# A change to a kernel

A Trainium2 kernel in raw Bass. Each change is traced through the code before it is run; then its result is given, and at the end why.

## The inputs

The reference program's inputs, by name, type and shape:

~~~text
x: float32 [16, 56, 128]
ctx_1024: float32 [16, 1500, 128]
mask_1x1xSxS2_ff0: float32 [1, 1, 56, 1500]
L0_attn_Wq: float32 [128, 128]
L0_attn_bq: float32 [128]
L0_attn_Wk: float32 [128, 128]
L0_attn_bk: float32 [128]
L0_attn_Wv: float32 [128, 128]
L0_attn_bv: float32 [128]
L0_attn_Wo: float32 [128, 128]
L0_attn_bo: float32 [128]
L0_attn_slopes: float32 [16]
L0_xattn_Wq: float32 [128, 128]
L0_xattn_bq: float32 [128]
L0_xattn_Wk: float32 [128, 128]
L0_xattn_bk: float32 [128]
L0_xattn_Wv: float32 [128, 128]
L0_xattn_bv: float32 [128]
L0_xattn_Wo: float32 [128, 128]
L0_xattn_bo: float32 [128]
L0_ffn_shared_w1: float32 [512, 128]
L0_ffn_shared_b1: float32 [512]
L0_ffn_shared_w2: float32 [128, 512]
L0_ffn_shared_b2: float32 [128]
L0_ffn_router_w: float32 [8, 128]
L0_ffn_router_b: float32 [8]
L0_ffn_spec_w1: float32 [8, 512, 128]
L0_ffn_spec_b1: float32 [8, 512]
L0_ffn_spec_w2: float32 [8, 128, 512]
L0_ffn_spec_b2: float32 [8, 128]
~~~

## The kernel

This version passes the check below. Parts that the changes do not touch are left out, as marked.

~~~python
from contextlib import ExitStack
import numpy as np
import concourse.bass as bass
from concourse import mybir
ALU = mybir.AluOpType
# ... lines 6 to 11 stand in the diff
B = 16
S = 56
TOK = B * S
NT = TOK // P
HALF = TOK // 2
H = 16
DH = P // H
PAIRS = H // 2
PQ = 2 * S
SK = 1500
KW = 125
KT = SK // KW
KC = 500
NKC = SK // KC
SKP = SK + 4
VC = DH + 1
VW = H * VC + 24
# ... lines 29 to 33 left out
SCALE = float(DH) ** -0.5
K_PART = (0, 1, 0, 1, 2, 0)
Q_PART = (0, 0, 1, 1, 0, 2)
ROWS = 16 * len(K_PART)
# ... lines 38 to 40 left out
    part = np.arange(P)
    eye = np.eye(P, dtype=np.float32)
# ... lines 43 to 52 left out
        tile, block = (h // 3, h % 3) if h < 12 else (h - 12, 3)
# ... lines 54 to 71 left out
BQ1, BK1, BV1, BQ2, BK2, BV2 = range(6)
ROW_BO1, ROW_BO2, ROW_RB, ROW_SL = 0, P, 2 * P, 2 * P + E
NROW = 2 * P + E + H
WQ1, WK1, WV1, WO1, WQ2, WK2, WV2, WO2 = range(8)
W1_AT, W2_AT, B1_AT = 0, F, 2 * F
NW = 2 * F + FC
def build(nc, x, x_t, ctx_t, mask, w_t, bias_cols, rows, router_t, experts, b2, constants, out):
    with ExitStack() as top:
        def sem(name):
            return top.enter_context(nc.semaphore(name))
        def tensors(stack):
            return lambda name, shape, dt=F32: stack.enter_context(nc.sbuf_tensor(name, shape, dt))
        sb = tensors(top)
        ps = top.enter_context(nc.psum_tensor("ps", [P, 8, 512], F32))
        const = sb("const", [P, NCONST])
        wts = sb("wts", [P, 8, P])
        bias = sb("bias", [P, 6])
        row = sb("row", [P, NROW])
        xn = sb("xn", [P, NT, P])
        xt = sb("xt", [P, TOK])
        att = sb("att", [P, TOK])
# ... lines 93 to 96 left out
        eye = c("eye")
        sel = c("sel").rearrange("p (k j m) -> p k j m", k=2, j=4)
        consts_in = sem("consts_in")
# ... lines 100 to 106 stand in the diff
        def self_attention():
            with ExitStack() as st:
                sa = tensors(st)
# ... lines 110 to 114 left out
                k_heads = [sa(f"k_heads_{u}", [P, 2, H, S]) for u in range(2)]
                sc = [sa(f"sc1_{u}", [P, H, S]) for u in range(2)]
                p_t = [sa(f"p_t_{u}", [PQ, PAIRS, P]) for u in range(2)]
# ... lines 118 to 124 stand in the diff
                alibi_ready = sem("alibi_ready")
                ones_ready = sem("ones_ready1")
# ... lines 127 to 129 left out
                v_ready = sem("v_ready1")
                scores_done = sem("scores_done1")
# ... lines 132 to 139 left out
                normed = sem("normed1")
                o_turned = sem("o_turned1")
                att_ready = sem("att_ready1")
# ... lines 143 to 155 left out
                def later(j, n):
                    return not isinstance(j, int) or j >= n
                with nc.Block() as block:
                    @block.sync
                    def _(sp):
                        sp.dma_start(xt[:, :], x_t).then_inc(x_in, 16)
                        sp.dma_start(wts[:, :, :], w_t).then_inc(x_in, 16)
                        sp.dma_start(bias[:, :], bias_cols).then_inc(x_in, 16)
# ... lines 164 to 169 stand in the diff
                    def _(pool):
# ... lines 171 to 176 stand in the diff
                            if later(j, 2):
                                pool.wait_ge(scores_done, j - 1)
# ... lines 179 to 186 left out
                            for b in range(2):
                                ks = k[:, bass.ds(j * PQ + b * S, S)]
                                nc.gpsimd.tensor_tensor(k_heads[u][:, b], ks.unsqueeze(1).to_broadcast([P, H, S]),
                                                        c("head").unsqueeze(2).to_broadcast([P, H, S]),
                                                        ALU.mult).then_inc(heads_ready, 1)
# ... lines 192 to 197 stand in the diff
                        for n, w in enumerate((WQ1, WK1)):
                            for a in range(2):
                                nc.tensor.matmul(ps[:, 2 * n + a, 0:HALF], wts[:, w, :],
                                                 xt[:, a * HALF:(a + 1) * HALF],
                                                 start=True, stop=True).then_inc(projected, 1)
# ... lines 203 to 212 stand in the diff
                                                        wts[:, WV1, :], start=True, stop=True)
                            last.then_inc(v_done, 1)
                            pe.wait_ge(heads_ready, 2 * j + 2)
                            if later(j, 2):
                                pe.wait_ge(scores_biased, j - 1)
                            for a in range(2):
                                for b in range(2):
                                    last = nc.tensor.matmul(
                                        ps[64 * b:64 * b + 64, 2 * u + a, 0:HALF], q_now[u][:, b, :],
# ... lines 222 to 228 stand in the diff
                            for p in range(PAIRS):
                                last = nc.tensor.transpose(
# ... lines 231 to 240 stand in the diff
                                        ps[64 * b:64 * b + 64, 7, 2 * VC * p:2 * VC * (p + 1)],
                                        p_t[u][:, p, 64 * b:64 * b + 64],
# ... lines 243 to 250 stand in the diff
                        def exp(j, u):
                            act.wait_ge(shifted, j + 1)
                            nc.scalar.activation(sc[u][:, :, :], sc[u][:, :, :], ACT.Exp).then_inc(exp_done, 1)
                        def copy(j, u):
                            act.wait_ge(turned, j + 1)
                            if later(j, 2):
# ... lines 257 to 266 stand in the diff
                                exp(j, u)
# ... lines 268 to 275 stand in the diff
                                                    bias[:, BQ1:BQ1 + 1], SCALE, ALU.add, ALU.mult)\
                                     .then_inc(qk_ready, 1)
                        for a in range(2):
# ... lines 279 to 284 stand in the diff
                        own = c("own").rearrange("p (h d) -> p h d", d=DH)
                        for u in range(2):
                            for b in range(2):
                                nc.vector.tensor_copy(v_own[u][:, b, :, DH:VC], own[0:PQ, :, 0:1])\
# ... lines 289 to 294 stand in the diff
                                dve.wait_ge(pv_done, j - 1)
                            for b in range(2):
                                last = nc.vector.tensor_tensor(
                                    v_own[u][:, b, :, 0:DH],
                                    ps[0:PQ, 6, b * P:(b + 1) * P].rearrange("p (h d) -> p h d", d=DH),
                                    own[0:PQ], ALU.mult)
                            last.then_inc(v_ready, 1)
                            dve.wait_ge(scores_done, j + 1)
                            if later(j, 2):
                                dve.wait_ge(turned, j - 1)
                            nc.vector.tensor_tensor(
                                sc[u][:, :, :].rearrange("p (a h) s -> p a (h s)", a=2),
                                ps[:, 2 * u:2 * u + 2, 0:HALF],
# ... lines 308 to 310 left out
                            nc.vector.tensor_reduce(row_max[u][:, :], sc[u][:, :, :], AX.X, ALU.max)\
                                     .then_inc(max_ready, 1)
                            dve.wait_ge(max_ready, j + 1)
# ... lines 314 to 333 stand in the diff
            stats, mv, rstd = named["stats"], named["mv"], named["rstd"]
            for t in range(NT):
# ... lines 336 to 343 left out
            for t in range(NT):
                nc.vector.tensor_scalar(target[:, t, :], y[:, t, :], mv[:, t, 0:1], rstd[:, t:t + 1],
                                        ALU.subtract, ALU.mult).then_inc(named["normal_ready"], 1)
# ... lines 347 to 350 left out
        def norm_names(tag, sx):
            named = {n: sem(f"{n}_{tag}") for n in
# ... lines 353 to 358 left out
        def project_and_norm(tag, w, bo_at):
            with ExitStack() as st:
# ... lines 361 to 367 left out
                with nc.Block() as block:
                    @block.gpsimd
                    def _(pool):
                        nc.gpsimd.tensor_tensor(xn[:, :, :], xn[:, :, :],
                                                row[:, bo_at:bo_at + P].unsqueeze(1).to_broadcast([P, NT, P]),
                                                ALU.add).then_inc(with_bias, 1)
                    @block.tensor
                    def _(pe):
                        for t in range(NT):
                            last = nc.tensor.matmul(ps[:, t // 4, (t % 4) * P:(t % 4 + 1) * P],
                                                    att[:, t * P:(t + 1) * P], wts[:, w, :],
                                                    start=True, stop=True)
                            if t in (3, NT - 1):
                                last.then_inc(product, 1)
                        for t in range(NT):
                            pe.wait_ge(named["normal_ready"], t + 1)
                            last = nc.tensor.transpose(ps[:, 2 + t // 4, (t % 4) * P:(t % 4 + 1) * P],
                                                       xn[:, t, :], eye)
                            if t in (3, NT - 1):
                                last.then_inc(turned, 1)
                    @block.scalar
                    def _(act):
                        deviation(act, named)
                        for n, (a, z) in enumerate(((0, 4), (4, NT))):
                            act.wait_ge(turned, n + 1)
                            nc.scalar.copy(xt[:, a * P:z * P], ps[:, 2 + n, 0:(z - a) * P]).then_inc(xt_ready, 1)
                    @block.vector
                    def _(dve):
                        dve.wait_ge(with_bias, 1)
                        for n, (a, z) in enumerate(((0, 4), (4, NT))):
                            dve.wait_ge(product, n + 1)
# ... lines 399 to 429 stand in the diff
                    values[u][0:KW, 4 * n:4 * n + 4, 0:H * VC].rearrange("p t (h e) -> p t h e", e=VC)[:, :, :, 0:DH],
                    ps[0:KW, bank, :].rearrange("p (t h d) -> p t h d", t=4, d=DH))
            def k_split(dve, u, n, bank, count, names):
                hi_ready, rest_ready, mid_ready, bank_read, parts_ready = names
                cols = slice(n * KC, (n + 1) * KC)
                nc.vector.tensor_scalar(k_part[u][:, 0, cols], ps[:, bank, 0:KC], bias[:, BK2:BK2 + 1], None,
                                        ALU.add).then_inc(hi_ready, 1)
                dve.wait_ge(hi_ready, count + 1)
                nc.vector.scalar_tensor_tensor(out=k_rest[:, :], in0=ps[:, bank, 0:KC],
                                               scalar=bias[:, BK2:BK2 + 1], in1=k_part[u][:, 0, cols],
                                               op0=ALU.add, op1=ALU.subtract).then_inc(rest_ready, 1)
                dve.wait_ge(rest_ready, count + 1)
                nc.vector.tensor_copy(k_part[u][:, 1, cols], k_rest[:, :]).then_inc(mid_ready, 1)
                dve.wait_ge(mid_ready, count + 1)
# ... lines 444 to 533 stand in the diff
                bank_read = sem("proj_bank_free")
# ... lines 535 to 538 left out
                v_ready = sem("values_ready")
# ... lines 540 to 545 left out
                scores_done = sem("scores_done2")
# ... lines 547 to 554 left out
                att_ready = sem("att_ready2")
# ... lines 556 to 563 left out
                with nc.Block() as block:
                    @block.sync
                    def _(sp):
                        def kstack(u):
# ... lines 568 to 587 stand in the diff
                                sp.wait_ge(scores_done, batch_scored)
                                kstack(u)
                        batches(sp, body)
                    @block.gpsimd
                    def _(pool):
                        def take(b, u):
# ... lines 594 to 604 stand in the diff
                            for p in range(PAIRS):
                                last = nc.tensor.matmul(
                                    ps[:, 2 * (t % 2) + p // 4, (p % 4) * PQ:(p % 4 + 1) * PQ],
                                    k_stack[u][:, p, t * KW:t * KW + P], q_now[u][:, p, :],
                                    start=True, stop=True)
                            last.then_inc(scores_done, 1)
# ... lines 611 to 622 left out
                        def unit(kind, u, n, m, bank):
                            pe.wait_ge(bank_read, m + 1)
                            last = (k_matmul if kind == "k" else v_matmul)(pe, u, n, bank)
# ... lines 626 to 632 stand in the diff
                            unit("v", 0, n, 6 + n, 6 + n % 2)
# ... lines 634 to 641 left out
                        def body(b, u, i, load, k_next, v_next):
                            for t in range(KT):
                                if t == 0:
                                    pe.wait_ge(v_ready, 3 * b + 3)
                                    pe.wait_ge(out_free, b + 1)
                                pe.wait_ge(exp_done, KT * b + t + 1)
# ... lines 648 to 658 left out
                                if v_next and t == 4:
                                    pe.wait_ge(out_free, b + 2)
                                    pe.wait_ge(terms_ready, b + 2)
                                    nc.tensor.matmul(ps[:, 5 - u, 256:256 + H], ones[:, :], terms[:, :],
# ... lines 663 to 669 stand in the diff
                        for kind in range(2):
# ... lines 671 to 678 left out
                    def _(act):
                        def body(b, u, i, load, k_next, v_next):
                            for t in range(KT):
                                if t == 0:
                                    act.wait_ge(shift_ready, b + 1)
                                act.wait_ge(scores_done, KT * b + t + 1)
                                act.wait_ge(probs_free, KT * b + t + 1)
                                s = 2 * (t % 2)
                                nc.scalar.activation(probs[t % 3][:, :, :], ps[:, s:s + 2, 0:HALF], ACT.Exp,
                                                     bias=shift[u][:, 0:1]).then_inc(exp_done, 1)
                        batches(act, body)
# ... lines 690 to 771 left out
            with nc.Block() as block:
                @block.vector
                def _(dve):
                    nc.vector.tensor_scalar(bad[:, 0:1], worst[:, :], GUARD, None, ALU.is_le).then_inc(bad_ready, 1)
                    nc.vector.tensor_scalar(bad[:, 1:2], mask_max[:, :], 0.0, None, ALU.is_equal)\
                             .then_inc(bad_ready, 1)
                    dve.wait_ge(counted, 1)
                    nc.vector.tensor_reduce(flag_f[:, :], ps[:, 0, 0:2], AX.X, ALU.min).then_inc(flag_ready, 1)
                    dve.wait_ge(flag_ready, 1)
                    nc.vector.tensor_scalar(flag[:, :], flag_f[:, :], P - 0.5, None, ALU.is_lt)\
                             .then_inc(flag_ready, 1)
                    dve.wait_ge(flag_ready, 2)
                @block.tensor
                def _(pe):
# ... lines 786 to 794 stand in the diff
                s_all = sg("s_all", [PQ, SK])
                p_t = sg("p_t_g", [KW, KT, PQ])
# ... lines 797 to 800 left out
                inv = sg("inv_g", [PQ, 1])
# ... lines 802 to 804 left out
                mask_in = sem("mask_in_g")
                ctx_g = sem("ctx_in_g")
                proj = sem("proj_done_g")
                k_hi, k_restr, k_mid, k_ready, v_ready = (sem(f"{n}_g") for n in
                                                          ("k_hi", "k_rest", "k_mid", "k_parts", "values"))
                stack_in = sem("kstack_in_g")
                scores_done = sem("scores_done_g")
# ... lines 812 to 826 left out
                with nc.Block() as block:
                    @block.sync
                    def _(sp):
                        sp.dma_start(mask_sb[:, :], mask).then_inc(mask_in, 16)
                        def body(b):
                            def held(value):
                                return value if isinstance(value, int) else sp.snap(value)
# ... lines 834 to 841 left out
                            for n, part in enumerate(K_PART):
                                sp.dma_start(k_stack[0][16 * n:16 * n + 16, :, :], k_part[0][:, part, :])\
                                  .then_inc(stack_in, 16)
# ... lines 845 to 851 left out
                        sp.wait_ge(stored, 16 * PAIRS * B)
                        sp.dma_start(att[:, :], scratch).then_inc(back_in, 16)
                    @block.gpsimd
                    def _(pool):
                        nc.gpsimd.memset(zero_total[:, :], 0.0).then_inc(zero_ready, 1)
                    @block.tensor
                    def _(pe):
                        def body(b):
                            pe.wait_ge(ctx_g, 16 * b + 16)
# ... lines 861 to 873 stand in the diff
                                if p or not isinstance(b, int):
# ... lines 875 to 880 left out
                                last.then_inc(scores_done, 1)
# ... lines 882 to 887 left out
                                pe.wait_ge(v_ready, 3 * b + 3)
# ... lines 889 to 900 left out
                    def _(act):
                        def body(b):
                            for p in range(PAIRS):
                                act.wait_ge(max_ready, PAIRS * b + p + 1)
                                nc.scalar.activation(s_all[:, :], s_all[:, :], ACT.Exp, bias=row_max[:, 0:1],
                                                     accum_out=total[:, 0:1]).then_inc(exp_done, 1)
                        body(0)
                        with act.Fori(1, B) as b:
                            body(b)
# ... lines 910 to 957 left out
        def feed_forward(w_exp):
            with ExitStack() as st:
# ... lines 960 to 987 left out
                with nc.Block() as block:
# ... lines 989 to 1079 left out
                    def _(dve):
# ... lines 1081 to 1140 left out
                        with dve.Fori(1, NE - 1) as e:
                            add(e)
                        add(NE - 1, last=True)
# ... lines 1144 to 1154 stand in the diff
            def _(sp):
                for r in range(3):
                    sp.dma_start(w_exp[r][:, :], experts[r]).then_inc(expert_in[r], 16)
# ... lines 1158 to 1186 left out
        "mask": np.tile(of(mask_1x1xSxS2_ff0).reshape(S, SK), (2, 1)),
# ... lines 1188 to 1198 left out
~~~

## The check

Each version is built for the chip and then run in the instruction-level simulator with its race detector on. The run must end, and the outputs must be finite and agree with the reference within bounds. A version can fail by a data race, a semaphore race, a deadlock, NaN or inf, wrong values, a read of memory that it has not written, or a refusal by the build. The simulator fills memory that was never written with NaN and refuses most reads of bytes that still belong to an earlier tile.

## Change 1, to the kernel above

~~~diff
--- before.py
+++ after.py
@@ -6,6 +6,7 @@
 ACT = mybir.ActivationFunctionType
 AX = mybir.AxisListType
 F32 = mybir.dt.float32
+F32R = mybir.dt.float32r
 BF16 = mybir.dt.bfloat16
 I32 = mybir.dt.int32
 P = 128
@@ -100,7 +101,28 @@
         x_in = sem("x_in")
         ctx_in = [sem("ctx_in_even"), sem("ctx_in_odd")]
         expert_in = [sem(f"expert_in_{i}") for i in range(3)]
-        ctx_buf = [sb(f"ctx_{u}", [P, SK]) for u in range(2)]
+        attention_memory, early_memory = top.enter_context(ExitStack()), top.enter_context(ExitStack())
+        sm, se = tensors(attention_memory), tensors(early_memory)
+        ctx_buf = [sm(f"ctx_{u}", [P, SK]) for u in range(2)]
+        ctx_part = [sm(f"ctx_part_{u}", [P, 2, SK], F32R) for u in range(2)]
+        wkv_part = sm("wkv_part", [P, 2, 2, P], F32R)
+        k_part = [sm(f"k_part_{u}", [P, 3, SKP], BF16) for u in range(2)]
+        values = [sm(f"values_{u}", [P, KT, VW]) for u in range(2)]
+        ones = sm("ones", [P, P])
+        worst = sm("worst", [P, 1])
+        mask_max = sm("mask_max", [P, 1])
+        q_max = sm("q_max", [P, B])
+        q_stack = sm("q_stack", [ROWS, PAIRS, B * PQ], BF16)
+        q_wide = se("q_wide", [P, 3, B, 2, S], BF16)
+        ctx_split = sem("ctx_split")
+        mask_in = sem("mask_in")
+        def split_r(eng, whole, hi, lo, done, count):
+            eng.tensor_copy(hi, whole).then_inc(done, 1)
+            eng.wait_ge(done, count + 1)
+            eng.tensor_tensor(lo, whole, hi.bitcast(F32), ALU.subtract).then_inc(done, 1)
+        def split_ctx(pool, b, u):
+            split_r(pool, ctx_buf[u][:, :], ctx_part[u][:, 0, :], ctx_part[u][:, 1, :], ctx_split, 2 * b)
+        PARTS = ((0, 0), (0, 1), (1, 0))
         def load_ctx(sp, b, u):
             sp.dma_start(ctx_buf[u][:, :], ctx_t[bass.ds(b, 1)].rearrange("a d k -> d (a k)"))\
               .then_inc(ctx_in[u], 16)
@@ -118,7 +140,11 @@
                 v_own = [sa(f"v_own_{u}", [PQ, 2, H, VC]) for u in range(2)]
                 row_max = [sa(f"row_max1_{u}", [P, H]) for u in range(2)]
                 inv = sa("inv1", [P, H])
-                o = sa("o1", [P, P])
+                o = [sa(f"o1_{u}", [P, P]) for u in range(2)]
+                mask_sb = sa("mask_rows", [PQ, SK])
+                pads = sem("pads_ready2")
+                wkv_split = sem("wkv_split")
+                mask_done = sem("mask_max_ready")
                 projected = sem("projected1")
                 qk_ready = sem("qk_ready1")
                 pads_zero = sem("pads_zero1")
@@ -164,6 +190,7 @@
                         sp.dma_start(const[:, :], constants).then_inc(consts_in, 16)
                         sp.dma_start(row[:, :], rows).then_inc(consts_in, 16)
                         sp.dma_start(xn[:, :, :], x.rearrange("(t p) d -> p t d", p=P)).then_inc(consts_in, 16)
+                        sp.dma_start(mask_sb[:, :], mask).then_inc(mask_in, 16)
                         load_ctx(sp, 0, 0)
                         load_ctx(sp, 1, 1)
                     @block.gpsimd
@@ -171,6 +198,8 @@
                         for u in range(2):
                             nc.gpsimd.memset(q_now[u][:, :, S:64], 0.0).then_inc(pads_zero, 1)
                         nc.gpsimd.memset(eps[:, :], EPS).then_inc(pads_zero, 1)
+                        nc.gpsimd.memset(q_wide[:, :, :, :, :].rearrange("p a b h s -> p (a b h s)"), 0.0)\
+                                 .then_inc(pads, 1)
                         pool.wait_ge(qk_ready, 4)
                         pool.wait_ge(consts_in, 48)
                         def front(j, u):
@@ -192,6 +221,20 @@
                         def back(j, u):
                             pass
                         sweep(front, back)(pool)
+                        for b in range(2):
+                            pool.wait_ge(ctx_in[b], 16)
+                            split_ctx(pool, b, b)
+                            if b == 0:
+                                for n in range(2):
+                                    split_r(pool, wts[:, WK2 + n, :], wkv_part[:, 0, n, :],
+                                            wkv_part[:, 1, n, :], wkv_split, 2 * n)
+                        for u in range(2):
+                            nc.gpsimd.memset(k_part[u][:, :, SK:SKP], 0.0).then_inc(pads, 1)
+                            nc.gpsimd.memset(values[u][:, :, H * VC:VW], 0.0).then_inc(pads, 1)
+                            nc.gpsimd.memset(values[u][:, :, 0:H * VC].rearrange("p t (h e) -> p t h e", e=VC)[:, :, :, DH:VC],
+                                             1.0).then_inc(pads, 1)
+                        nc.gpsimd.memset(ones[:, :], 1.0).then_inc(pads, 1)
+                        nc.gpsimd.memset(worst[:, :], 0.0).then_inc(pads, 1)
                     @block.tensor
                     def _(pe):
                         pe.wait_ge(x_in, 48)
@@ -203,10 +246,20 @@
                         pe.wait_ge(pads_zero, 3)
                         pe.wait_ge(consts_in, 48)
                         pe.wait_ge(qk_ready, 4)
+                        def turn_o(j, u):
+                            pe.wait_ge(normed, j + 1)
+                            pe.wait_ge(v_ready, n_pairs if isinstance(j, int) and j >= n_pairs - 2 else j + 3)
+                            if later(j, 1):
+                                pe.wait_ge(att_ready, j)
+                            nc.tensor.transpose(ps[:, 6, 256:384], o[u][:, :], eye).then_inc(o_turned, 1)
                         def front(j, u):
+                            if later(j, 1):
+                                turn_p(j - 1, 1 - u)
                             pe.wait_ge(staged, j + 1)
                             if later(j, 1):
                                 pe.wait_ge(v_ready, j)
+                            if later(j, 3):
+                                pe.wait_ge(att_ready, j - 2)
                             for b in range(2):
                                 last = nc.tensor.matmul(ps[0:PQ, 6, b * P:(b + 1) * P],
                                                         x_now[u][:, b].rearrange("p r s -> p (r s)"),
@@ -222,7 +275,9 @@
                                         k_heads[u][:, b, a * 8:a * 8 + 8, :].rearrange("p h s -> p (h s)"),
                                         start=True, stop=True)
                             last.then_inc(scores_done, 1)
-                        def back(j, u):
+                            if later(j, 2):
+                                turn_o(j - 2, u)
+                        def turn_p(j, u):
                             pe.wait_ge(exp_done, j + 1)
                             if later(j, 1):
                                 pe.wait_ge(p_t_ready, j)
@@ -231,10 +286,14 @@
                                     ps[0:PQ, 4 + p // 4, (p % 4) * P:(p % 4 + 1) * P],
                                     sc[u][:, 2 * p:2 * p + 2, :].rearrange("p h s -> p (h s)"), eye)
                             last.then_inc(turned, 1)
+                        def back(j, u):
+                            if isinstance(j, int) and j == n_pairs - 1:
+                                turn_p(j, u)
+                                turn_o(j - 1, 1 - u)
                             pe.wait_ge(p_t_ready, j + 1)
                             pe.wait_ge(v_ready, j + 1)
                             if later(j, 1):
-                                pe.wait_ge(att_ready, j)
+                                pe.wait_ge(normed, j)
                             for p in range(PAIRS):
                                 for b in range(2):
                                     last = nc.tensor.matmul(
@@ -243,8 +302,8 @@
                                         v_own[u][:, b, 2 * p:2 * p + 2, :].rearrange("p h e -> p (h e)"),
                                         start=True, stop=True)
                             last.then_inc(pv_done, 1)
-                            pe.wait_ge(normed, j + 1)
-                            nc.tensor.transpose(ps[:, 7, 256:384], o[:, :], eye).then_inc(o_turned, 1)
+                            if isinstance(j, int) and j == n_pairs - 1:
+                                turn_o(j, u)
                         sweep(front, back)(pe)
                     @block.scalar
                     def _(act):
@@ -257,10 +316,9 @@
                                 act.wait_ge(pv_done, j - 1)
                             nc.scalar.copy(p_t[u][:, :, :].rearrange("p (a n) m -> p a (n m)", a=2),
                                            ps[0:PQ, 4:6, :]).then_inc(p_t_ready, 1)
-                        exp(0, 0)
-                        exp(1, 1)
-                        copy(0, 0)
-                        copy(1, 1)
+                        for j in range(2):
+                            exp(j, j)
+                            copy(j, j)
                         with act.Fori(0, n_pairs // 2 - 1) as i:
                             for u in range(2):
                                 j = 2 * i + 2 + u
@@ -268,8 +326,8 @@
                                 copy(j, u)
                     @block.vector
                     def _(dve):
+                        nc.vector.memset(mask_max[:, :], 0.0).then_inc(mask_done, 1)
                         dve.wait_ge(x_in, 48)
-                        dve.wait_ge(consts_in, 48)
                         for a in range(2):
                             dve.wait_ge(projected, a + 1)
                             nc.vector.tensor_scalar(q[:, a * HALF:(a + 1) * HALF], ps[:, a, 0:HALF],
@@ -279,6 +337,7 @@
                             dve.wait_ge(projected, a + 3)
                             nc.vector.tensor_scalar(k[:, a * HALF:(a + 1) * HALF], ps[:, 2 + a, 0:HALF],
                                                     bias[:, BK1:BK1 + 1], None, ALU.add).then_inc(qk_ready, 1)
+                        dve.wait_ge(consts_in, 48)
                         nc.vector.tensor_tensor(alibi[:, :, :], c("dist").unsqueeze(1).to_broadcast([P, H, S]),
                                                 row[:, ROW_SL:ROW_SL + H].unsqueeze(2).to_broadcast([P, H, S]),
                                                 ALU.mult).then_inc(alibi_ready, 1)
@@ -289,6 +348,10 @@
                                          .then_inc(ones_ready, 1)
                         dve.wait_ge(ones_ready, 4)
                         dve.wait_ge(alibi_ready, 1)
+                        dve.wait_ge(mask_in, 16)
+                        dve.wait_ge(mask_done, 1)
+                        nc.vector.tensor_reduce(mask_max[0:PQ, :], mask_sb[:, :], AX.X, ALU.max,
+                                                apply_absolute_value=True).then_inc(mask_done, 1)
                         def front(j, u):
                             dve.wait_ge(v_done, j + 1)
                             if later(j, 2):
@@ -314,20 +377,27 @@
                             nc.vector.tensor_tensor(sc[u][:, :, :], sc[u][:, :, :],
                                                     row_max[u][:, :].unsqueeze(2).to_broadcast([P, H, S]),
                                                     ALU.subtract).then_inc(shifted, 1)
+                            if later(j, 2):
+                                keep(j - 2)
                         def back(j, u):
+                            if isinstance(j, int) and j == n_pairs - 1:
+                                keep(j - 1)
                             dve.wait_ge(pv_done, j + 1)
                             pv = ps[:, 7, 0:H * VC].rearrange("p (h e) -> p h e", e=VC)
                             nc.vector.reciprocal(inv[:, :].unsqueeze(2), pv[:, :, DH:VC]).then_inc(inv_ready, 1)
                             dve.wait_ge(inv_ready, j + 1)
-                            if later(j, 1):
-                                dve.wait_ge(o_turned, j)
-                            nc.vector.tensor_tensor(o[:, :].rearrange("p (h d) -> p h d", d=DH), pv[:, :, 0:DH],
+                            if later(j, 2):
+                                dve.wait_ge(o_turned, j - 1)
+                            nc.vector.tensor_tensor(o[u][:, :].rearrange("p (h d) -> p h d", d=DH), pv[:, :, 0:DH],
                                                     inv[:, :].unsqueeze(2).to_broadcast([P, H, DH]),
                                                     ALU.mult).then_inc(normed, 1)
+                            if isinstance(j, int) and j == n_pairs - 1:
+                                keep(j)
+                        def keep(j):
                             dve.wait_ge(o_turned, j + 1)
                             nc.vector.tensor_scalar(
                                 att[:, bass.ds(j * PQ, PQ)].rearrange("p (b s) -> p b s", b=2),
-                                ps[:, 7, 256:384].rearrange("p (b s) -> p b s", b=2)[:, :, 0:S],
+                                ps[:, 6, 256:384].rearrange("p (b s) -> p b s", b=2)[:, :, 0:S],
                                 bias[:, BV1:BV1 + 1], None, ALU.add).then_inc(att_ready, 1)
                         sweep(front, back)(dve)
         def normalise(dve, act_done, named, y, target):
@@ -399,31 +469,82 @@
                             nc.vector.tensor_tensor(y[:, a:z, :], ps[:, n, 0:(z - a) * P].rearrange("p (t d) -> p t d", d=P),
                                                     xn[:, a:z, :], ALU.add).then_inc(named["y_ready"], 1)
                         normalise(dve, None, named, y, xn)
+        def cross_queries():
+            with ExitStack() as st:
+                sq = tensors(st)
+                q = sq("q2", [P, TOK])
+                rest = sq("q_rest", [P, TOK])
+                q_part = sq("q_part", [P, 3, TOK], BF16)
+                projected = sem("projected2")
+                q_ready = sem("q_ready2")
+                hi_ready = sem("q_hi_ready")
+                rest_ready = sem("q_rest_ready")
+                mid_ready = sem("q_mid_ready")
+                lo_ready = sem("q_lo_ready")
+                spread_d = sem("q_spread_vector")
+                stack_in = sem("q_stack_in")
+                qmax_ready = sem("q_max_ready")
+                with nc.Block() as block:
+                    @block.sync
+                    def _(sp):
+                        sp.wait_ge(spread_d, 6)
+                        for n, part in enumerate(Q_PART):
+                            sp.dma_start(q_stack[16 * n:16 * n + 16, :, :],
+                                         q_wide[:, part].rearrange("p b h s -> p (b h s)")).then_inc(stack_in, 16)
+                        sp.wait_ge(stack_in, 16 * len(Q_PART))
+                    @block.tensor
+                    def _(pe):
+                        for a in range(2):
+                            nc.tensor.matmul(ps[:, a, 0:HALF], wts[:, WQ2, :], xt[:, a * HALF:(a + 1) * HALF],
+                                             start=True, stop=True).then_inc(projected, 1)
+                    @block.vector
+                    def _(dve):
+                        halves = [slice(a * HALF, (a + 1) * HALF) for a in range(2)]
+                        for a in range(2):
+                            dve.wait_ge(projected, a + 1)
+                            nc.vector.tensor_scalar(q[:, halves[a]], ps[:, a, 0:HALF], bias[:, BQ2:BQ2 + 1], SCALE,
+                                                    ALU.add, ALU.mult).then_inc(q_ready, 1)
+                        dve.wait_ge(q_ready, 2)
+                        nc.vector.tensor_copy(q_part[:, 0, :], q[:, :]).then_inc(hi_ready, 1)
+                        dve.wait_ge(hi_ready, 1)
+                        nc.vector.tensor_tensor(rest[:, :], q[:, :], q_part[:, 0, :], ALU.subtract)\
+                                 .then_inc(rest_ready, 1)
+                        dve.wait_ge(rest_ready, 1)
+                        nc.vector.tensor_copy(q_part[:, 1, :], rest[:, :]).then_inc(mid_ready, 1)
+                        dve.wait_ge(mid_ready, 1)
+                        nc.vector.tensor_tensor(q_part[:, 2, :], rest[:, :], q_part[:, 1, :], ALU.subtract)\
+                                 .then_inc(lo_ready, 1)
+                        dve.wait_ge(lo_ready, 1)
+                        for part in range(3):
+                            for h in range(2):
+                                rows_ = slice(64 * h, 64 * h + 64)
+                                nc.vector.tensor_copy(q_wide[rows_, part, :, h, :],
+                                                      q_part[rows_, part, :].rearrange("p (b s) -> p b s", s=S))\
+                                         .then_inc(spread_d, 1)
+                        nc.vector.tensor_reduce(q_max[:, :], q[:, :].rearrange("p (b s) -> p b s", s=S), AX.X,
+                                                ALU.max, apply_absolute_value=True).then_inc(qmax_ready, 1)
         def cross_attention(top_b):
             sx = tensors(top_b)
-            q_stack = sx("q_stack", [ROWS, PAIRS, B * PQ], BF16)
-            k_part = [sx(f"k_part_{u}", [P, 3, SKP], BF16) for u in range(2)]
             k_stack = [sx(f"k_stack_{u}", [ROWS, PAIRS, SKP], BF16) for u in range(2)]
-            values = [sx(f"values_{u}", [P, KT, VW]) for u in range(2)]
             k_rest = sx("k_rest", [P, KC])
             k_max = [sx(f"k_max_{u}", [P, 1]) for u in range(2)]
-            q_max = sx("q_max", [P, B])
             terms = sx("terms", [P, H])
             bound = sx("bound", [P, 1])
-            worst = sx("worst", [P, 1])
             shift = [sx(f"shift_{u}", [P, 1]) for u in range(2)]
-            ones = sx("ones", [P, P])
-            mask_max = sx("mask_max", [P, 1])
             flag = sx("flag", [P, 1], I32)
             def k_matmul(pe, u, n, bank):
-                return nc.tensor.matmul(ps[:, bank, 0:KC], wts[:, WK2, :], ctx_buf[u][:, n * KC:(n + 1) * KC],
-                                        start=True, stop=True)
+                for w, x_ in PARTS:
+                    last = nc.tensor.matmul(ps[:, bank, 0:KC], wkv_part[:, w, 0, :],
+                                            ctx_part[u][:, x_, n * KC:(n + 1) * KC],
+                                            start=(w + x_ == 0), stop=(w == 1))
+                return last
             def v_matmul(pe, u, n, bank):
                 for i in range(4):
                     t = 4 * n + i
-                    last = nc.tensor.matmul(ps[0:KW, bank, i * P:(i + 1) * P],
-                                            ctx_buf[u][:, t * KW:(t + 1) * KW], wts[:, WV2, :],
-                                            start=True, stop=True)
+                    for w, x_ in PARTS:
+                        last = nc.tensor.matmul(ps[0:KW, bank, i * P:(i + 1) * P],
+                                                ctx_part[u][:, x_, t * KW:(t + 1) * KW], wkv_part[:, w, 1, :],
+                                                start=(w + x_ == 0), stop=(w == 1))
                 return last
             def v_evacuate(u, n, bank):
                 return nc.vector.tensor_copy(
@@ -444,90 +565,11 @@
                 nc.vector.tensor_tensor(k_part[u][:, 2, cols], k_rest[:, :], k_part[u][:, 1, cols],
                                         ALU.subtract).then_inc(parts_ready, 1)
             with ExitStack() as st:
-                sq = tensors(st)
-                q = sq("q2", [P, TOK])
-                rest = sq("q_rest", [P, TOK])
-                q_part = sq("q_part", [P, 3, TOK], BF16)
-                q_wide = sq("q_wide", [P, 3, B, 2, S], BF16)
-                mask_sb = sq("mask_rows", [PQ, SK])
-                mask_in = sem("mask_in")
-                projected = sem("projected2")
-                q_ready = sem("q_ready2")
-                hi_ready = sem("q_hi_ready")
-                rest_ready = sem("q_rest_ready")
-                mid_ready = sem("q_mid_ready")
-                lo_ready = sem("q_lo_ready")
-                spread_d = sem("q_spread_vector")
-                zeroed = sem("q_wide_zero")
-                stack_in = sem("q_stack_in")
-                pads = sem("pads_ready2")
-                mask_done = sem("mask_max_ready")
-                with nc.Block() as block:
-                    @block.sync
-                    def _(sp):
-                        sp.dma_start(mask_sb[:, :], mask).then_inc(mask_in, 16)
-                        sp.wait_ge(zeroed, 1)
-                        sp.wait_ge(spread_d, 6)
-                        for n, part in enumerate(Q_PART):
-                            sp.dma_start(q_stack[16 * n:16 * n + 16, :, :],
-                                         q_wide[:, part].rearrange("p b h s -> p (b h s)")).then_inc(stack_in, 16)
-                        sp.wait_ge(stack_in, 16 * len(Q_PART))
-                    @block.tensor
-                    def _(pe):
-                        for a in range(2):
-                            nc.tensor.matmul(ps[:, a, 0:HALF], wts[:, WQ2, :], xt[:, a * HALF:(a + 1) * HALF],
-                                             start=True, stop=True).then_inc(projected, 1)
-                    @block.gpsimd
-                    def _(pool):
-                        nc.gpsimd.memset(q_wide[:, :, :, :, :].rearrange("p a b h s -> p (a b h s)"), 0.0)\
-                                 .then_inc(zeroed, 1)
-                        for u in range(2):
-                            nc.gpsimd.memset(k_part[u][:, :, SK:SKP], 0.0).then_inc(pads, 1)
-                            nc.gpsimd.memset(values[u][:, :, H * VC:VW], 0.0).then_inc(pads, 1)
-                            nc.gpsimd.memset(values[u][:, :, 0:H * VC].rearrange("p t (h e) -> p t h e", e=VC)[:, :, :, DH:VC],
-                                             1.0).then_inc(pads, 1)
-                        nc.gpsimd.memset(ones[:, :], 1.0).then_inc(pads, 1)
-                        nc.gpsimd.memset(worst[:, :], 0.0).then_inc(pads, 1)
-                    @block.vector
-                    def _(dve):
-                        halves = [slice(a * HALF, (a + 1) * HALF) for a in range(2)]
-                        for a in range(2):
-                            dve.wait_ge(projected, a + 1)
-                            nc.vector.tensor_scalar(q[:, halves[a]], ps[:, a, 0:HALF], bias[:, BQ2:BQ2 + 1], SCALE,
-                                                    ALU.add, ALU.mult).then_inc(q_ready, 1)
-                        dve.wait_ge(q_ready, 2)
-                        nc.vector.tensor_copy(q_part[:, 0, :], q[:, :]).then_inc(hi_ready, 1)
-                        dve.wait_ge(hi_ready, 1)
-                        nc.vector.tensor_tensor(rest[:, :], q[:, :], q_part[:, 0, :], ALU.subtract)\
-                                 .then_inc(rest_ready, 1)
-                        dve.wait_ge(rest_ready, 1)
-                        nc.vector.tensor_copy(q_part[:, 1, :], rest[:, :]).then_inc(mid_ready, 1)
-                        dve.wait_ge(mid_ready, 1)
-                        nc.vector.tensor_tensor(q_part[:, 2, :], rest[:, :], q_part[:, 1, :], ALU.subtract)\
-                                 .then_inc(lo_ready, 1)
-                        dve.wait_ge(lo_ready, 1)
-                        dve.wait_ge(zeroed, 1)
-                        for part in range(3):
-                            for h in range(2):
-                                rows_ = slice(64 * h, 64 * h + 64)
-                                nc.vector.tensor_copy(q_wide[rows_, part, :, h, :],
-                                                      q_part[rows_, part, :].rearrange("p (b s) -> p b s", s=S))\
-                                         .then_inc(spread_d, 1)
-                        nc.vector.tensor_reduce(q_max[:, :], q[:, :].rearrange("p (b s) -> p b s", s=S), AX.X,
-                                                ALU.max, apply_absolute_value=True).then_inc(mask_done, 1)
-                        dve.wait_ge(mask_in, 16)
-                        dve.wait_ge(pads, 8)
-                        nc.vector.memset(mask_max[:, :], 0.0).then_inc(mask_done, 1)
-                        dve.wait_ge(mask_done, 2)
-                        nc.vector.tensor_reduce(mask_max[0:PQ, :], mask_sb[:, :], AX.X, ALU.max,
-                                                apply_absolute_value=True).then_inc(mask_done, 1)
-            with ExitStack() as st:
                 sp_ = tensors(st)
                 q_now = [sp_(f"q_now2_{u}", [ROWS, PAIRS, PQ], BF16) for u in range(2)]
                 probs = [sp_(f"probs_{r}", [P, 2, HALF]) for r in range(3)]
                 outs = sp_("outs", [P, 4, B, S])
-                inv = sp_("inv2", [P, TOK])
-                num = sp_("num2", [P, TOK])
+                inv, num = xt, att
                 kstack_in = [sem("kstack_in_even"), sem("kstack_in_odd")]
                 q_now_ready = sem("q_now_ready")
                 proj_done = sem("proj_done")
@@ -568,20 +610,19 @@
                             for n, part in enumerate(K_PART):
                                 sp.dma_start(k_stack[u][16 * n:16 * n + 16, :, :], k_part[u][:, part, :])\
                                   .then_inc(kstack_in[u], 16)
+                        load_ctx(sp, 2, 0)
                         for b in range(2):
                             sp.wait_ge(k_ready, 3 * (b + 1))
                             kstack(b)
-                        sp.wait_ge(proj_done, 9)
-                        load_ctx(sp, 2, 0)
                         def held(value):
                             return value if isinstance(value, int) else sp.snap(value)
                         def body(b, u, i, load, k_next, v_next):
                             third = held(b + 3)
-                            values_made = held(6 * b + 12)
+                            split = held(2 * b + 4)
                             parts_made = held(3 * b + 9)
                             batch_scored = held(KT * b + KT)
                             if load:
-                                sp.wait_ge(proj_done, values_made)
+                                sp.wait_ge(ctx_split, split)
                                 load_ctx(sp, third, 1 - u)
                             if k_next:
                                 sp.wait_ge(k_ready, parts_made)
@@ -594,11 +635,22 @@
                             nc.gpsimd.tensor_copy(q_now[u][:, :, :], q_stack[:, :, bass.ds(b * PQ, PQ)])\
                                      .then_inc(q_now_ready, 1)
                         take(0, 0)
-                        take(1, 1)
-                        with pool.Fori(0, B // 2 - 1) as i:
+                        def body(b, u, i):
+                            if isinstance(b, int) and b == 0:
+                                pool.wait_ge(proj_done, 9)
+                            else:
+                                pool.wait_ge(proj_done, 6 * b + 6)
+                                pool.wait_ge(scores_done, KT * b)
+                            pool.wait_ge(ctx_in[u], 16 * (i + 2))
+                            take(b + 1, 1 - u)
+                            split_ctx(pool, b + 2, u)
+                        for u in range(2):
+                            body(u, u, 0)
+                        with pool.Fori(1, B // 2 - 1) as i:
                             for u in range(2):
-                                pool.wait_ge(scores_done, KT * (2 * i + 1 + u))
-                                take(2 * i + 2 + u, u)
+                                body(2 * i + u, u, i)
+                        pool.wait_ge(scores_done, KT * (B - 2))
+                        take(B - 1, 1)
                     @block.tensor
                     def _(pe):
                         def scores(u, t):
@@ -626,7 +678,6 @@
                             last.then_inc(proj_done, 1)
                         pe.sem_inc(probs_free, 3)
                         for b in range(2):
-                            pe.wait_ge(ctx_in[b], 16)
                             for n in range(3):
                                 unit("k", b, n, 3 * b + n, 6 + (3 * b + n) % 2)
                         for n in range(3):
@@ -663,7 +714,7 @@
                                                      start=True, stop=True).then_inc(bound_done, 1)
                                 if k_next and t in (5, 6, 7):
                                     if t == 5:
-                                        pe.wait_ge(ctx_in[u], 16 * (i + 2))
+                                        pe.wait_ge(ctx_split, 2 * b + 6)
                                     unit("k", u, t - 5, 6 * b + 12 + t - 5, 6 + (t - 1) % 2)
                         batches(pe, body)
                         pe.wait_ge(out_free, B + 2)
@@ -786,9 +837,9 @@
                     pe.wait_ge(bad_ready, 2)
                     nc.tensor.matmul(ps[:, 0, 0:2], ones[:, :], bad[:, :], start=True, stop=True)\
                              .then_inc(counted, 1)
-            return flag, q_stack, k_part, k_stack, values, k_matmul, v_matmul, v_evacuate, k_split
+            return flag, k_stack, k_split
         def general_cross_attention(shared):
-            _, q_stack, k_part, k_stack, values, k_matmul, v_matmul, v_evacuate, k_split = shared
+            _, k_stack, k_split = shared
             with ExitStack() as st:
                 sg = tensors(st)
                 mask_sb = sg("mask_g", [PQ, SK])
@@ -861,13 +912,19 @@
                             for n in range(3):
                                 if n == 2 or not isinstance(b, int):
                                     pe.wait_ge(k_ready, 3 * b + n - 1 if n < 2 else 3 * b + 1)
-                                k_matmul(pe, 0, n, 6 + n % 2).then_inc(proj, 1)
+                                nc.tensor.matmul(ps[:, 6 + n % 2, 0:KC], wts[:, WK2, :],
+                                                 ctx_buf[0][:, n * KC:(n + 1) * KC],
+                                                 start=True, stop=True).then_inc(proj, 1)
                             for n in range(3):
                                 if n == 0:
                                     pe.wait_ge(k_ready, 3 * b + 3)
                                 if n == 2:
                                     pe.wait_ge(v_ready, 3 * b + 1)
-                                v_matmul(pe, 0, n, 6 + n % 2).then_inc(proj, 1)
+                                for t in range(4 * n, 4 * n + 4):
+                                    last = nc.tensor.matmul(ps[0:KW, 6 + n % 2, (t % 4) * P:(t % 4 + 1) * P],
+                                                            ctx_buf[0][:, t * KW:(t + 1) * KW], wts[:, WV2, :],
+                                                            start=True, stop=True)
+                                last.then_inc(proj, 1)
                             pe.wait_ge(stack_in, 16 * len(K_PART) * (b + 1))
                             for p in range(PAIRS):
                                 j = PAIRS * b + p
@@ -1144,11 +1201,14 @@
                         normalise(dve, None, named, acc, xn)
         self_attention()
         project_and_norm("self", WO1, ROW_BO1)
+        cross_queries()
+        early_memory.close()
         with ExitStack() as cross:
             shared = cross_attention(cross)
             again = nc.values_load(shared[0][0:1, 0:1], min_val=0, max_val=1)
             with nc.If(again > 0):
                 general_cross_attention(shared)
+        attention_memory.close()
         w_exp = [sb(f"w_exp_{r}", [P, NW]) for r in range(3)]
         with nc.Block() as block:
             @block.sync
~~~

### Trace

1. The hunks, in order.
   - `F32R` is added.
   - `ctx_buf`, `k_part`, `values`, `ones`, `worst`, `mask_max`, `q_max` and `q_stack` move to `attention_memory`. `ctx_part` and `wkv_part` are new there, `q_wide` goes to `early_memory`, and `ctx_split` and the split helpers are new.
   - Self attention gets two `o` buffers, the mask load and maximum, and Pool splits and memsets. `turn_p` moves into the next front, `turn_o` is delayed by two pairs, and its output moves from bank 7 to bank 6, columns 256:384.
   - ACT order, the vector constants wait and `keep` change.
   - `cross_queries` becomes its own function. K and V products use three float32r terms.
   - `inv, num = xt, att`. SP, Pool and PE handshakes around context loads change.
   - The general path's tuple and matmuls change, and `attention_memory.close()` comes before `w_exp`.

2. Lifetimes. `early_memory.close()` follows `cross_queries`, whose SP ends with `sp.wait_ge(stack_in, 16 * len(Q_PART))`, so all six reads of `q_wide` have landed. `attention_memory.close()` follows both cross paths. The inner stacks close first, so allocation stays nested.

3. Space in cross attention, bytes per partition: `ctx_buf` 12000, `ctx_part` 24000, `wkv_part` 2048, `k_part` 18048, `values` 16128, `ones` 512, `q_stack` 28672, `k_stack` 48128, `k_rest` 2000, `q_now` 3584, `probs` 10752, `outs` 14336. That is 180208. `wts` plus `xn`, `xt`, `att` add 14848, giving 195056. The Trainium skill's SBUF page gives about 208 KiB usable, 212992. About 17.9 KB remains for `const`, `row` and small tensors, some of whose widths are left out. The visible constants (`eye` 128, `sel` 1024, `own` 128, `head`, `dist`) take near 5.4 KB. No overflow follows.

4. Does bank 6 collide? `sweep` is left out. The calls `turn_p(j - 1)` in front j and the tail in the last back fit the order front(j+1), back(j). PE front(j) writes 6[0:256] after `v_ready >= j`, and from j=3 after `att_ready >= j-2`.
   - j=3 waits for keep(0). The `o` turn of pair 0 was written in front(2) and read by keep(0) in vector front(2).
   - `turn_o(1)` in front(3) waits `v_ready >= 4`, so the vector read of V for pair 3 is finished, and `att_ready >= 1`.
   - In back(7), `turn_o(6)` waits `v_ready >= 8` and `att_ready >= 6`. `turn_o(7)` waits `att_ready >= 7`, made by `keep(6)`.
   Every PE write has its preceding vector read waited for. The bank is ordered, which the skill's PSUM page requires even for disjoint columns.

5. Bank 7 and the temporaries. PE back(j) waits `normed >= j`. The normalising multiply is the last reader of bank 7, and `inv_ready` precedes it. `o[u]` is rewritten after `o_turned >= j-1`, so pair j-2's transpose is done. `turn_p` waits `p_t_ready >= j` before reusing banks 4 and 5.

6. Can the new order hang? Middle trip, j=3:
   - PE turns pair 2 after exp 2, multiplies V, makes scores, then waits for `v_ready >= 4` and `normed >= 2`. Vector back(1) gives normed 2 before front(3), and front(3) gives v_ready 4 before its keep(1). keep(1) waits for `o_turned >= 2`, which PE now posts.
   - ACT runs exp(3), then copy(3). copy(3) needs turned 4 (PE front 4) and pv_done 2 (PE back 1), with neither behind ACT's later work.
   - At the start, copy(0) needs PE front(1), which needs exp(0) only.
   - At the end, vector does keep(6), normalises 7, then keep(7), matching PE's turn_p(7), turn_o(6), PV, turn_o(7).
   No cycle appears.

7. Moved inputs. Vector uses `bias` before `consts_in`, yet `bias` belongs to `x_in` and `wait_ge(x_in, 48)` stays. Alibi comes after the constants wait. The mask memset is ordered by `mask_done >= 1` before the reduction of rows 0:PQ. Pool reads `wts` for the split after `qk_ready >= 4`, itself downstream of `x_in`.

8. Initial splits. Batch 0 takes `ctx_split` from 0 to 2, batch 1 to 4. Each waits for its high half (1, then 3) before subtracting. The Pool page's warning about cores is met by that wait. `wkv_part` waits at 1 and 3. `WK2 + 1` is `WV2`. Both halves are written as F32R by engine instructions before PE reads them in a later block. The block boundary carries the removed `ctx_in` and `pads` waits, provided it joins the engines as the existing block-to-block `xn` and `xt` use needs.

9. Steady buffers. The prologue gives k0, k1, v0: proj_done 9. Pool body 0 waits 9 and `ctx_in[0] >= 32`, then overwrites `ctx_part[0]` for batch 2, whose old readers k0 and v0 are done. Body 1 waits 12, covering v1. Body 13 waits 84. k units in body b are `6 * b + 12 + t - 5`, so v13 fills 81..83 and 84 is right. PE waits `2 * b + 6` before K of b+2, the exact finish of that split.

10. Loads. SP starts load 2 at once. The old `ctx_buf[0]` was already split. Body b waits `2 * b + 4` and loads b+3 over batch b+1: 4 for b=0, 28 for b=12. Pool's last split is batch 15 in body 13, where i=6 waits 128, the eighth odd load. SP's body 12 supplies it.

11. `q_now`. take(0), then b+1 for b=0..13, then 15. take(2,0) waits scores_done 12, take(15,1) waits 168, so batches 0 and 13 have released their slots. take(b+1) waits for load b+2, issued in SP body b-1, so PE is not needed to release it. The PE wait on `q_now_ready` is left out. Nothing printed closes a cycle.

12. Sums. `PARTS` starts at (0,0) and stops at (1,0). The four V groups in one bank finish one after another, so the next start clears only finished bits. Outputs are 500 and 4×128 columns, one bank each. The omitted low-by-low term is second order. The Trainium skill does not say that 125 float32r stationary columns are illegal.

13. Aliases. `xt` was last read by the Q projection. `att` was last read by the first output projection. The final use of `num` and `inv` is left out. In-place elementwise division at unchanged addresses would be sound, but it cannot be confirmed.

14. General path. `v_evacuate` is no longer returned or unpacked, while it is local to `cross_attention`. Is it still called there? The vector lines 910 to 957 are left out. A surviving call would stop the build with an undefined name. The printed lines hold no such call, so this remains the largest doubt. The two replaced matmul forms match the original operands and increments.

15. The riskiest new access is Pool's overwrite of `ctx_part[u]`, closed by `pool.wait_ge(proj_done, 6 * b + 6)`, with 9 for the first. No printed line yields a certain fault. A pass is forecast, with a build refusal as the main alternative.

Verdict before the run: it passes the check (chance of passing: 70 in 100).

### Result

The version passed the check.

## Why change 1 passed

A near version failed with a data race:

~~~text
PsumBankConflict: PSUM bank conflict (core 0): PE WRITE(ps) and the earlier DVE READ(ps) both use PSUM bank 7, partitions 0-31, and nothing orders them: the earlier instruction is DVE instruction #26 and engine PE is only synchronized with DVE instructions through #23.
[cut]
~~~

From that version to this one (the hunks that bear on the fault; 2 others are left out):

~~~diff
--- before.py
+++ after.py
@@ -249,7 +249,8 @@
                         def turn_o(j, u):
                             pe.wait_ge(normed, j + 1)
+                            pe.wait_ge(v_ready, n_pairs if isinstance(j, int) and j >= n_pairs - 2 else j + 3)
                             if later(j, 1):
                                 pe.wait_ge(att_ready, j)
-                            nc.tensor.transpose(ps[:, 7, 256:384], o[u][:, :], eye).then_inc(o_turned, 1)
+                            nc.tensor.transpose(ps[:, 6, 256:384], o[u][:, :], eye).then_inc(o_turned, 1)
                         def front(j, u):
                             if later(j, 1):
@@ -258,4 +259,6 @@
                             if later(j, 1):
                                 pe.wait_ge(v_ready, j)
+                            if later(j, 3):
+                                pe.wait_ge(att_ready, j - 2)
                             for b in range(2):
                                 last = nc.tensor.matmul(ps[0:PQ, 6, b * P:(b + 1) * P],
@@ -263,6 +266,4 @@
                                                         wts[:, WV1, :], start=True, stop=True)
                             last.then_inc(v_done, 1)
-                            if later(j, 2):
-                                turn_o(j - 2, u)
                             pe.wait_ge(heads_ready, 2 * j + 2)
                             if later(j, 2):
@@ -275,4 +276,6 @@
                                         start=True, stop=True)
                             last.then_inc(scores_done, 1)
+                            if later(j, 2):
+                                turn_o(j - 2, u)
                         def turn_p(j, u):
                             pe.wait_ge(exp_done, j + 1)
@@ -354,7 +357,4 @@
                             if later(j, 2):
                                 dve.wait_ge(pv_done, j - 1)
-                                keep_later = True
-                            else:
-                                keep_later = False
                             for b in range(2):
                                 last = nc.vector.tensor_tensor(
@@ -363,6 +363,4 @@
                                     own[0:PQ], ALU.mult)
                             last.then_inc(v_ready, 1)
-                            if keep_later:
-                                keep(j - 2)
                             dve.wait_ge(scores_done, j + 1)
                             if later(j, 2):
@@ -380,4 +378,6 @@
                                                     row_max[u][:, :].unsqueeze(2).to_broadcast([P, H, S]),
                                                     ALU.subtract).then_inc(shifted, 1)
+                            if later(j, 2):
+                                keep(j - 2)
                         def back(j, u):
                             if isinstance(j, int) and j == n_pairs - 1:
@@ -398,5 +398,5 @@
                             nc.vector.tensor_scalar(
                                 att[:, bass.ds(j * PQ, PQ)].rearrange("p (b s) -> p b s", b=2),
-                                ps[:, 7, 256:384].rearrange("p (b s) -> p b s", b=2)[:, :, 0:S],
+                                ps[:, 6, 256:384].rearrange("p (b s) -> p b s", b=2)[:, :, 0:S],
                                 bias[:, BV1:BV1 + 1], None, ALU.add).then_inc(att_ready, 1)
                         sweep(front, back)(dve)
~~~

The easiest place to break was the delayed transpose of `o`. In the near version `turn_o` wrote bank 7 and `keep` read it there, while PE's `back(j)` guarded its PV writes to bank 7 only with `pe.wait_ge(normed, j)`. That wait does not cover the later `keep`.

Counting the printed compute calls, starting at 1, with the sweep order front(2), back(1), DVE #23 is the normalising multiply of pair 0 and #26 is `keep(0)`, placed there just after pair 2's two `v_own` multiplies. The message says PE is synchronised through #23, which matches `normed >= 1`. The PE write is likely pair 1's PV matmul in `back(1)`.

This version puts the transpose in `ps[:, 6, 256:384]`, so `normed` follows the last DVE read of bank 7. Bank 6 is shared with the V product, and two added lines help to order it. The `v_ready` wait in `turn_o` (`j + 3`, capped at `n_pairs`) makes the V read finish before the transpose. `pe.wait_ge(att_ready, j - 2)` in `front` makes `keep(j - 3)` finish before the next V product. Disjoint columns would not help: the skill's PSUM page sets the rule by bank and quadrant, and the message reports bank and partitions.

The trace in hindsight. The forecast was right. Steps 4 and 5 decided it: step 4 orders bank 6 with 4 and 1 for `turn_o(1)`, 8 and 6 for `turn_o(6)`, and step 5 shows that `normed` closes bank 7.

One clause is false, in step 11: PE is needed for load b+2. SP issues it in body b-1, after body b-2 has waited for `k_ready` and for `sp.wait_ge(scores_done, batch_scored)`, and Pool's body also waits for `proj_done`. That PE work belongs to batches up to b and does not need take(b+1), so the step's finding of no cycle still holds. 

The recounts agree: 180208 and 195056 bytes, `proj_done` 84 in body 13, load waits 4 and 28, `scores_done` 12 and 168.

Step 4 rested on the left-out `sweep`, step 3 on unseen constant widths, and steps 11, 13 and 14 on left-out lines. Step 3 summed only the cross-attention phase. The pass settles that the build found space and no undefined name, and that the checked run had no hang. Whether the general branch ran is not shown, and the chip is not run.

To carry over. When a PSUM transpose and its evacuation are delayed past neighbouring matmuls, list every engine's accesses to that bank and its quadrants and check that each PE write is ordered behind the last read by a wait that covers it, whatever the columns.
